# A change to a kernel

A Trainium2 kernel in raw Bass. Each change is traced through the code before it is run; then its result is given, and at the end why.

## The inputs

From the reference program:

~~~python
kernel_name = 'mk_conv_attn_hybrid_d2_conv_nchw512_r4_95f944'
~~~

The reference program's inputs, by name, type and shape:

~~~text
x: float32 [16, 128, 16, 16]
L0_conv_K_w: float32 [49, 128]
L0_conv_K_b: float32 [49]
L0_conv_conv0_w: float32 [128, 128]
L0_conv_conv0_b: float32 [128]
L0_conv_ln_w: float32 [128, 7, 7]
L0_conv_ln_b: float32 [128, 7, 7]
L0_conv_conv1_w: float32 [128, 128]
L0_conv_conv1_b: float32 [128]
L1_ffn_router_w: float32 [128, 8]
L1_ffn_router_b: float32 [8]
L1_ffn_w1: float32 [8, 128, 256]
L1_ffn_b1: float32 [8, 256]
L1_ffn_wg: float32 [8, 256, 256]
L1_ffn_bg: float32 [8, 256]
L1_ffn_wv: float32 [8, 256, 256]
L1_ffn_bv: float32 [8, 256]
L1_ffn_w2: float32 [8, 256, 128]
L1_ffn_b2: float32 [8, 128]
~~~

## The kernel

This version passes the check below. Parts that the changes do not touch are left out, as marked.

~~~python
from contextlib import ExitStack
import numpy as np
import concourse.bass as bass
from concourse import mybir
F32 = mybir.dt.float32
BF16 = mybir.dt.bfloat16
F32R = mybir.dt.float32r
U32 = mybir.dt.uint32
I32 = mybir.dt.int32
ALU = mybir.AluOpType
ACT = mybir.ActivationFunctionType
AX = mybir.AxisListType
P = 128
BATCH, C, SIDE_IN, TAPS = 16, 128, 16, 7
# ... lines 15 to 18 left out
PAIRS = BATCH // 2
CHUNKS = HW // P
TILES = 2 * CHUNKS
PAIR_TOKENS = 2 * HW
TOKENS = BATCH * HW
EXPERTS, HID = 8, 256
# ... lines 25 to 33 left out
ROWS = EXPERTS * REGION + P
ROW = C + 4
# ... lines 36 to 38 left out
def constants():
    k = np.arange(P)
    ident = np.eye(P)
    group = (k[:, None] // GROUP == k[None, :] // GROUP) / GROUP
    mean = np.full((P, P), 1.0 / (C * KK))
    before = (k[:, None] < k[None, :]).astype(np.float64)
# ... lines 45 to 71 left out
def spread(ap, axis, n):
    ap = ap.unsqueeze(axis)
    shape = list(ap.shape)
    shape[axis] = n
    return ap.broadcast_to(shape)
def build(nc, a_in, out):
    ctx = ExitStack()
    def sb(name, shape, dt=F32):
        return ctx.enter_context(nc.sbuf_tensor(name, shape, dt))
    def sem(name):
        return ctx.enter_context(nc.semaphore(name))
    with ctx:
        rows_dram = nc.dram_tensor("rows_dram", (ROWS, ROW), F32, kind="Internal").ap()
        moe_dram = nc.dram_tensor("moe_dram", (2 * TOKENS, C), F32, kind="Internal").ap()
# ... lines 86 to 88 left out
        ident, group_avg, mean_all = cst("ident"), cst("group"), cst("mean")
# ... lines 90 to 95 left out
        before = sb("before", [P, P], BF16)
        ones = sb("ones", [P, P], BF16)
        small = sb("small", [P, a_in["small"].shape[1]])
        kw_t, c0_t, c1_t = small[:, 0:KKP], small[:, 64:192], small[:, 192:320]
# ... lines 100 to 114 stand in the diff
        gn_mv = sb("gn_mv", [P, 2, 2, 2])
# ... lines 116 to 156 left out
        t2 = sb("t2", [P, PAIRS, TILES, C])
        ln2_raw = sb("ln2_raw", [P, TILES, 6])
        ln2_mv = sb("ln2_mv", [P, TILES, 2])
        ln2_var = sb("ln2_var", [P, TILES])
        ln2_rstd = sb("ln2_rstd", [P, TILES])
        row = sb("row", [P, 2, TILES, 2, ROW])
        z2t = sb("z2t", [P, PAIR_TOKENS])
        minus_half = sb("minus_half", [P, TILES])
        iota8 = sb("iota8", [P, EXPERTS])
        dest = sb("dest", [P, PAIRS, TILES, 2], U32)
        logits = sb("logits", [P, TILES, EXPERTS])
# ... lines 168 to 175 left out
        base = sb("base", [P, 2, EXPERTS])
# ... lines 177 to 180 left out
        banks = [ctx.enter_context(nc.psum_tensor(f"bank{i}", [P, 512], F32)) for i in range(8)]
        bank_k, bank_t, bank_b, bank_o, bank_s0, bank_s1, bank_d0, bank_d1 = banks
# ... lines 183 to 187 left out
        ld_xt = [sem("ld_xt0"), sem("ld_xt1")]
# ... lines 189 to 202 stand in the diff
        pt_psum, pt_done, fraw_psum, fraw_done = sem("pt_psum"), sem("pt_done"), sem("fraw_psum"), sem("fraw_done")
# ... lines 204 to 208 left out
        what_psum, zhat_done = sem("what_psum"), sem("zhat_done")
# ... lines 210 to 218 left out
        z2_done, row2_done, z2t_psum, z2t_done = sem("z2_done"), sem("row2_done"), sem("z2t_psum"), sem("z2t_done")
        logit_psum, logits_done = sem("logit_psum"), sem("logits_done")
        route_step = sem("route_step")
# ... lines 222 to 235 stand in the diff
            return min(max(i - stage + 1, 0), PAIRS)
        N, A, B, D, E = 0, 1, 2, 4, 5
        CC = 3
        expert_rounds = [1, 2, 3, 4, 5, 6, PAIRS + 3, PAIRS + 4]
        def experts_through(i):
            return sum(r <= i for r in expert_rounds)
        def expert_in(i):
            return experts_through(i) - 1 if i in expert_rounds else None
        def after(eng, semaphore, count):
            if count > 0:
                eng.wait_ge(semaphore, count)
        with nc.Block() as block:
            @block.sync
            def _(sp):
# ... lines 250 to 252 left out
                def load_w(e):
                    sp.dma_start(wgv[:, e % 2, :, 0:HID],
                                 a_in["wg"][e].rearrange("(h p) f -> p h f", p=P)).then_inc(ld_w[e % 2], 16)
                    sp.dma_start(wgv[:, e % 2, :, HID:2 * HID],
                                 a_in["wv"][e].rearrange("(h p) f -> p h f", p=P)).then_inc(ld_w[e % 2], 16)
                    sp.dma_start(w1t[:, e % 2, :, :],
                                 a_in["w1t"][e].rearrange("(h p) d -> p h d", p=P)).then_inc(ld_w[e % 2], 16)
                load_x(0)
                sp.dma_start(const[:, 0:STARTS["fwd"]], a_in["const"][:, 0:STARTS["fwd"]]).then_inc(ld_c1, 16)
                sp.dma_start(small[:, :], a_in["small"]).then_inc(ld_c1, 16)
                load_x(1)
# ... lines 264 to 272 stand in the diff
                    if p < EXPERTS - 1:
                        reload_w(p)
# ... lines 275 to 293 stand in the diff
                        for k in range(2):
                            pool.indirect_dma_start(
                                rows_dram, bass.IndirectOffsetOnAxis(ap=slot[:, f % 2, 2 * t + k:2 * t + k + 1], axis=0),
                                row[:, f % 2, t, k, :], None).then_inc(sent[f % 2], 16)
                for i in range(rounds):
# ... lines 299 to 312 left out
                    if c is not None:
                        pool.wait_ge(ln_var_done, c + 1)
                        after(pool, z_done, c)
                        pool.tensor_tensor(ln_rstd[:, :], ln_var[:, :], minus_half[:, :], ALU.pow).then_inc(ln_rstd_done, 1)
                    if d is not None:
                        pool.wait_ge(ln2_var_done, d + 1)
                        after(pool, z2_done, d)
                        pool.tensor_tensor(ln2_rstd[:, :], ln2_var[:, :], minus_half[:, :], ALU.pow).then_inc(ln2_rstd_done, 1)
                experts["gpsimd"](pool)
            @block.scalar
            def _(act):
# ... lines 324 to 331 stand in the diff
                    after(act, logit_psum, e)
                    act.activation(z2t[:, :], bank_t[:, :], ACT.Copy).then_inc(z2t_done, 1)
                    act.activation(row[:, e % 2, :, 1, 0:C], row[:, e % 2, :, 0, 0:C], ACT.Copy).then_inc(row2_done, 1)
                for i in range(rounds):
                    n, a, b, c, d, e, _ = stages(i)
                    x = expert_in(i)
                    if a is not None:
                        act.wait_ge(gt_psum, a + 1)
# ... lines 340 to 347 stand in the diff
                        after(act, fcen_done, b)
# ... lines 349 to 391 left out
                    if a is not None:
# ... lines 393 to 400 stand in the diff
                        after(act, conv0_psum, a - 1)
# ... lines 402 to 408 stand in the diff
            def _(dve):
                dve.memset(ones[:, :], 1.0)
                def layer_norm_stats(src, raw, mv, var, stats_step, var_done, p):
# ... lines 412 to 416 left out
                        last = dve.bn_aggr(mv[:, t, :], raw[:, t, :])
# ... lines 418 to 423 stand in the diff
                    dve.tensor_tensor(w_low[:, columns], bank_d0[:, :], w_high[:, columns], ALU.subtract).then_inc(wlow_done, 1)
                def products(c):
# ... lines 426 to 431 left out
                    dve.tensor_tensor(prod[:, 3, :], w[:, 1, :], g[:, 0, :], ALU.mult).then_inc(prod_done, 1)
                def spectrum(c):
# ... lines 434 to 436 left out
                    dve.tensor_tensor(zhat[0:WIDE, 1, :], prod[:, 2, :], prod[:, 3, :], ALU.add).then_inc(zhat_done, 1)
                def rest_products(c):
                    dve.wait_ge(ghat_done, 2 * c + 2)
                    dve.wait_ge(what_psum, 2 * c + 2)
                    dve.tensor_tensor(zhat[0:BOTH, 2:4, :], bank_d1[0:BOTH, :].rearrange("p (r c) -> p r c", r=2),
                                      spread(ghat[0:BOTH, c % 2, 2, :], 1, 2), ALU.mult).then_inc(zhat_done, 1)
                for i in range(rounds):
                    n, a, b, c, d, e, _ = stages(i)
                    x = expert_in(i)
# ... lines 446 to 451 stand in the diff
                        after(dve, fsqs_done, b)
                        dve.tensor_tensor(fcen[:, :, :], f0[:, :, :], spread(bank_b[:, 128:130], 2, KK), ALU.subtract).then_inc(fcen_done, 1)
                    if a is not None:
                        dve.wait_ge(keys_done, a + 1)
                        dve.reduce_max(kmax[:, :], bank_k[:, 0:HW], AX.X).then_inc(key_step, 1)
                    if e is not None:
                        dve.wait_ge(ln2_rstd_done, e + 1)
# ... lines 459 to 475 stand in the diff
                        dve.wait_ge(fcen_done, b + 1)
                        dve.tensor_tensor(flw[:, :, :], fcen[:, :, :], spread(ln_w, 1, 2), ALU.mult).then_inc(flw_done, 1)
# ... lines 478 to 484 left out
                    if n is not None:
                        dve.wait_ge(ld_x[n % 2], 16 * (n // 2 + 1))
                        for s in range(2):
                            last = dve.bn_stats(gn_raw[:, n % 2, s, :], xc[:, n % 2, s * HW:(s + 1) * HW])
# ... lines 489 to 499 stand in the diff
                        after(dve, pt_psum, a)
                        dve.tensor_scalar(kprob[:, :], kexp[:, :], krec[:, 0:1], None, ALU.mult).then_inc(kprob_done, 1)
                    if e is not None:
                        dve.wait_ge(logits_done, e + 1)
# ... lines 504 to 523 left out
                    if b is not None:
                        dve.wait_ge(fvar_psum, b + 1)
                        dve.tensor_scalar(fvar[:, :], bank_b[:, 132:134], EPS, None, ALU.add).then_inc(fvar_done, 1)
                    if e is not None:
                        dve.wait_ge(route_step, 7 * e + 3)
                        dve.tensor_tensor(either[:, :, :], chosen[:, :, 0, :], chosen[:, :, 1, :], ALU.add).then_inc(either_done, 1)
                    if e is not None:
# ... lines 531 to 536 stand in the diff
                        dve.tensor_tensor(gn_dev[:, :], gn_mv[:, n % 2, :, 0], bank_d1[:, 0:2], ALU.subtract).then_inc(gn_step, 1)
                        dve.tensor_copy(gn_mean[:, n % 2, :], bank_d1[:, 0:2])
                        dve.wait_ge(gn_step, 3 * n + 2)
                        dve.tensor_tensor(gn_sq[:, :], gn_dev[:, :], gn_dev[:, :], ALU.mult).then_inc(gn_step, 1)
# ... lines 541 to 596 left out
                    if b is not None:
# ... lines 598 to 601 left out
                        dve.tensor_tensor(filt[:, :, :], bank_b[0:KK, 256:512].rearrange("k (s c) -> k s c", s=2),
                                          spread(c1_b[:, :], 1, 2), ALU.add).then_inc(filt_done, 1)
# ... lines 604 to 614 stand in the diff
                        for t in range(TILES):
                            last = dve.tensor_scalar(z[:, c % 2, t, :], t1[:, c % 2, t, :], ln_mv[:, t, 0:1], ln_rstd[:, t:t + 1],
                                                     ALU.subtract, ALU.mult)
                        last.then_inc(z_done, 1)
                    if d is not None:
# ... lines 620 to 627 left out
                        layer_norm_stats(t2[:, d], ln2_raw, ln2_mv, ln2_var, ln2_step, ln2_var_done, d)
# ... lines 629 to 640 stand in the diff
                pe.wait_ge(ld_c1, 32)
# ... lines 642 to 648 left out
                def router_input(i, e):
                    pe.wait_ge(z2_done, e + 1)
                    after(pe, gt_done, through(i, A))
                    after(pe, qt_done, through(i, D))
                    for t in range(TILES):
# ... lines 654 to 665 stand in the diff
                    after(pe, gt_done, through(i, A))
                    after(pe, z2t_done, through(i - 1, E))
                    after(pe, qt_done, d)
                    for t in range(TILES):
                        h, s = divmod(t, 2)
# ... lines 671 to 681 stand in the diff
                    x = expert_in(i)
                    if a is not None:
# ... lines 684 to 687 left out
                        for h in range(CHUNKS):
                            for s in range(2):
                                last = pe.transpose(bank_t[:, h * 2 * C + s * C:h * 2 * C + (s + 1) * C],
                                                    gbuf[:, a % 2, s * HW + h * P:s * HW + (h + 1) * P], ident)
                        last.then_inc(gt_psum, 1)
                        after(pe, fraw_done, a)
# ... lines 694 to 700 stand in the diff
                        after(pe, filt_done, b)
                        after(pe, pos_done, through(i - 1, E))
                        pe.matmul(bank_b[:, 0:2 * KK], c0_t, fraw[:, b % 2, :, :].rearrange("p s k -> p (s k)"), start=True, stop=True).then_inc(conv0_psum, 1)
                    if c is not None:
                        pe.wait_ge(filt_done, c + 1)
                        if c == 0:
                            pe.wait_ge(ld_c2, 16)
# ... lines 708 to 714 stand in the diff
                                             start=True, stop=True)
                            if r % 2:
                                last.then_inc(what_psum, 1)
                    if b is not None:
                        pe.wait_ge(f0_done, b + 1)
                        pe.matmul(bank_b[:, 128:130], mean_all, fsum[:, :], start=True, stop=True).then_inc(fmean_psum, 1)
                        pe.wait_ge(gt_done, b + 1)
# ... lines 722 to 746 left out
                    if b is not None:
# ... lines 748 to 754 stand in the diff
                        for h in range(CHUNKS):
                            last = pe.transpose(bank_k[:, HW + h * P:HW + (h + 1) * P], kprob[:, h * P:(h + 1) * P], ident)
                        last.then_inc(pt_psum, 1)
# ... lines 758 to 764 stand in the diff
                        after(pe, t2_done, through(i - 1, D))
# ... lines 766 to 804 left out
                    if b is not None:
                        pe.wait_ge(frelu_done, b + 1)
                        after(pe, pos_done, through(i, E))
                        for s in range(2):
                            last = pe.matmul(bank_b[0:KK, 256 + s * C:256 + (s + 1) * C], frelu[:, s, :], c1_t, start=True, stop=True)
# ... lines 810 to 830 stand in the diff
    TURNS = NB // U
# ... lines 832 to 850 left out
    table = sb("table", [1, 2, P], I32)
# ... lines 852 to 864 stand in the diff
    silu = sb("silu", [P, 2, HID])
    gated = sb("gated", [P, 2, HID])
# ... lines 867 to 875 stand in the diff
    S = {n: sem("moe_" + n) for n in names}
    xs_loaded = [sem(f"moe_xs_loaded{u}") for u in range(U)]
    ys_sent = [sem(f"moe_ys_sent{u}") for u in range(U)]
    y_loaded = [sem(f"moe_y_loaded{p}") for p in range(PAIRS)]
# ... lines 880 to 913 left out
    def sync(sp):
# ... lines 915 to 920 left out
        def load(j, u, it, first, last):
            if not first:
                sp.wait_ge(ys_sent[u], 16 * it)
            row0 = sp.value_load(table[0:1, 0, bass.ds(j, 1)], min_val=0, max_val=ZERO)
            sp.dma_start(xs[:, u, :], rows_dram[bass.ds(row0, P), :]).then_inc(xs_loaded[u], 16)
        over_blocks(sp, load)
        for u in range(U):
            sp.wait_ge(ys_sent[u], 16 * TURNS)
        halves = moe_dram.rearrange("(k n p t) c -> k n p (t c)", k=2, n=P, t=TILES)
        for p in range(PAIRS):
            for k, dst in ((0, y_first), (1, y_second)):
# ... lines 932 to 948 stand in the diff
            if not (last and u == U - 1):
# ... lines 950 to 981 stand in the diff
            n[0] += 1
            instruction.then_inc(S["chain"], 1)
            dve.wait_ge(S["chain"], n[0])
        dve.wait_ge(S["consts"], 1)
        dve.wait_ge(S["triangle"], 1)
        dve.wait_ge(g["base_done"], PAIRS)
        dve.tensor_copy(pad_at[:, :], base[0:1, 0, :]).then_inc(S["pad_at_ready"], 1)
# ... lines 989 to 1000 left out
        dve.tensor_tensor(block_row[:, :], start[:, :], channel_rows[:, :], ALU.add).then_inc(S["block_ready"], 1)
# ... lines 1002 to 1028 stand in the diff
            for u in range(U):
                step(turn * U + u, u, turn, turn)
        with dve.Fori(2, TURNS - 1) as it:
            for u in range(U):
# ... lines 1033 to 1039 stand in the diff
            dve.wait_ge(y_loaded[p], 16 * 2)
            dve.tensor_tensor(t2[:, p, :, :], t2[:, p, :, :], y_first[:, p, :, :], ALU.add).then_inc(S["sum1_done"], 1)
            dve.wait_ge(S["sum1_done"], p + 1)
            dve.tensor_tensor(y_second[:, p, :, :], t2[:, p, :, :], y_second[:, p, :, :], ALU.add).then_inc(S["sum_done"], 1)
    def tensor(pe):
# ... lines 1045 to 1054 stand in the diff
        def x_transpose(u, it):
# ... lines 1056 to 1064 stand in the diff
            pe.matmul(bank_h[u % 2][:, :], x_low[:, u % 2, :], w_high[:, bass.ds(e * (2 * HID), 2 * HID)], start=False, stop=True).then_inc(S["h_psum"], 1)
        def gated_transpose(j, v):
            pe.wait_ge(S["gated_done"], j + 1)
            for h in range(2):
                last = pe.transpose(bank_g[v][:, h * P:(h + 1) * P], gated[:, v, h * P:(h + 1) * P], ident)
# ... lines 1070 to 1079 stand in the diff
        def step(j, u, it, first, last):
            if first and u == 0:
# ... lines 1082 to 1097 left out
            if not (first and u < 2):
                down(j - 2, u % 2, known[u - 2])
        over_blocks(pe, step)
        gated_transpose(NB - 1, (NB - 1) % 2)
# ... lines 1102 to 1108 stand in the diff
    f = {k: np.asarray(v) for k, v in inputs.items()}
    x = f["x"].reshape(BATCH, C, HW)
    small = np.zeros((P, 428), np.float32)
# ... lines 1112 to 1120 left out
    bgv = np.concatenate([f["L1_ffn_bg"].reshape(EXPERTS, 2, P), f["L1_ffn_bv"].reshape(EXPERTS, 2, P)], 1)
# ... lines 1122 to 1145 left out
~~~

## The check

Each version is built for the chip and then run in the instruction-level simulator with its race detector on. The run must end, and the outputs must be finite and agree with the reference within bounds. A version can fail by a data race, a semaphore race, a deadlock, NaN or inf, wrong values, a read of memory that it has not written, or a refusal by the build. The simulator fills memory that was never written with NaN and refuses most reads of bytes that still belong to an earlier tile.

## Change 1, to the kernel above

~~~diff
--- before.py
+++ after.py
@@ -100,15 +100,20 @@
         router_w, ln_w, ln_b = small[:, 320:328], small[:, 328:377], small[:, 377:426]
         key_b, c0_b = small[:, 426:427], small[:, 427:428]
         c1_b = sb("c1_b", [KK, C])
-        router_b = sb("router_b", [P, EXPERTS])
+        router_b = sb("router_b", [1, EXPERTS])
+        router_0 = sb("router_0", [P, EXPERTS])
+        router_d = sb("router_d", [P, EXPERTS])
         w1t = sb("w1t", [P, 2, 2, C])
+        w1d = sb("w1d", [P, 2, C])
         wgv = sb("wgv", [P, 2, 2, 2 * HID])
         b1c = sb("b1c", [P, EXPERTS * 2])
         bgv = sb("bgv", [P, EXPERTS * 4])
+        bgt = sb("bgt", [EXPERTS * 4, P])
+        bg_row = sb("bg_row", [1, 2, 2 * HID])
         w_high = sb("w_high", [P, EXPERTS * 2 * HID], F32R)
         w_low = sb("w_low", [P, EXPERTS * 2 * HID], F32R)
         w2_all = sb("w2_all", [P, EXPERTS * 2 * C])
-        b2 = sb("b2", [EXPERTS, C])
+        b2_all = sb("b2_all", [P, EXPERTS * C])
         xc = sb("xc", [P, 2, PAIR_TOKENS])
         xt = sb("xt", [P, PAIRS, TILES, C])
         gn_raw = sb("gn_raw", [P, 2, 2, 6])
@@ -189,14 +194,17 @@
         ld_w = [sem("ld_w0"), sem("ld_w1")]
         ld_bias = sem("ld_bias")
         ld_c1b, ld_router = sem("ld_c1b"), sem("ld_router")
-        ld_w2 = sem("ld_w2")
+        ld_w2, ld_b2 = sem("ld_w2"), sem("ld_b2")
+        ld_bg = [sem("ld_bg0"), sem("ld_bg1")]
+        router_sub, router_done = sem("router_sub"), sem("router_done")
+        bgt_psum, bgt_done = sem("bgt_psum"), sem("bgt_done")
         const_ready = sem("const_ready")
         iota_ready = sem("iota_ready")
         gn_step = sem("gn_step")
         gn_mv_done, gn_avg, gn_e2_done = sem("gn_mv_done"), sem("gn_avg"), sem("gn_e2_done")
         gn_avg2, gn_var_done, gn_rstd_done, g_done = sem("gn_avg2"), sem("gn_var_done"), sem("gn_rstd_done"), sem("g_done")
         wmul_psum, whigh_done, wlow_done = sem("wmul_psum"), sem("whigh_done"), sem("wlow_done")
-        wbias_psum, wbias_done = sem("wbias_psum"), sem("wbias_done")
+        wdiff_done, wbias_done = sem("wdiff_done"), sem("wbias_done")
         keys_done, gt_psum, gt_done = sem("keys_done"), sem("gt_psum"), sem("gt_done")
         key_step = sem("key_step")
         kshift_done, kexp_done, krec_done, kprob_done = sem("kshift_done"), sem("kexp_done"), sem("krec_done"), sem("kprob_done")
@@ -222,14 +230,12 @@
         lshift_done, lexp_done, either_done = sem("lshift_done"), sem("lexp_done"), sem("either_done")
         rank_psum, base_done, pos_done, row_done = sem("rank_psum"), sem("base_done"), sem("pos_done"), sem("row_done")
         sent = [sem("sent0"), sem("sent1")]
-        bias_col = sb("bias_col", [P, EXPERTS * 4])
         STAGES = 7
         rounds = PAIRS + STAGES - 1
-        B2_ROUND = PAIRS + 3
         experts = expert_programs(sb, sem, out, dict(
-            rows_dram=rows_dram, moe_dram=moe_dram, ident=ident, ones=ones, iota8=iota8, base=base, bias_col=bias_col,
-            b2=b2, w_high=w_high, w_low=w_low, w2_all=w2_all, t2=t2, first=xt, banks=banks, sent=sent, ld_w2=ld_w2,
-            minus_half=minus_half, base_done=base_done, iota_ready=iota_ready, wbias_done=wbias_done, z2t_done=z2t_done))
+            rows_dram=rows_dram, moe_dram=moe_dram, ident=ident, iota8=iota8, base=base,
+            b2_all=b2_all, w_high=w_high, w_low=w_low, w2_all=w2_all, t2=t2, first=xt, banks=banks, sent=sent, ld_w2=ld_w2, ld_b2=ld_b2,
+            minus_half=minus_half, base_done=base_done, iota_ready=iota_ready, wlow_done=wlow_done, z2t_done=z2t_done))
         def stages(i):
             return [p if 0 <= p < PAIRS else None for p in range(i, i - STAGES, -1)]
         def through(i, stage):
@@ -264,9 +270,17 @@
                 load_w(0)
                 sp.dma_start(const[:, STARTS["fwd"]:CONST_COLS], a_in["const"][:, STARTS["fwd"]:CONST_COLS]).then_inc(ld_c2, 16)
                 load_w(1)
+                def load_bg(e):
+                    sp.dma_start(bg_row[0:1, e % 2, :].rearrange("o (r f) -> o r f", f=P),
+                                 bgt[4 * e:4 * e + 4, :]).then_inc(ld_bg[e % 2], 16)
+                sp.wait_ge(bgt_done, 1)
+                load_bg(0)
+                load_bg(1)
                 def reload_w(x):
-                    sp.wait_ge(wbias_psum, x - 1)
+                    sp.wait_ge(wmul_psum, x - 1)
                     load_w(x)
+                    sp.wait_ge(wbias_done, x - 1)
+                    load_bg(x)
                 for p in range(2, PAIRS):
                     sp.wait_ge(g_done, p - 1)
                     load_x(p)
@@ -275,19 +289,21 @@
                     if p < 2 + PAIRS // 2:
                         sp.dma_start(xt[:, 2 * p - 4:2 * p - 2], a_in["xt"][:, 2 * p - 4:2 * p - 2]).then_inc(ld_xt[p % 2], 16)
                 sp.dma_start(w2_all[:, :], a_in["w2"]).then_inc(ld_w2, 16)
+                sp.dma_start(b2_all[:, :], a_in["b2"].rearrange("e c -> (e c)").partition_broadcast(P)).then_inc(ld_b2, 16)
                 reload_w(EXPERTS - 1)
                 experts["sync"](sp)
             @block.gpsimd
             def _(pool):
                 pool.memset(minus_half[:, :], -0.5)
                 pool.memset(row[:, :, :, :, C:ROW], 0.0)
+                pool.memset(row[:, :, :, 0, 0:1], 1.0).then_inc(iota_ready, 1)
                 pool.iota(iota8[:, :], pattern=[[1, EXPERTS]], base=0, channel_multiplier=0,
                           allow_small_or_imprecise_dtypes=True).then_inc(iota_ready, 1)
                 pool.iota(base[:, 0, :], pattern=[[REGION, EXPERTS]], base=0, channel_multiplier=0,
                           allow_small_or_imprecise_dtypes=True).then_inc(iota_ready, 1)
                 pool.iota(dest[:, :, :, :], pattern=[[TILES, PAIRS], [1, TILES], [TOKENS, 2]],
                           base=0, channel_multiplier=PAIRS * TILES).then_inc(iota_ready, 1)
-                pool.wait_ge(iota_ready, 3)
+                pool.wait_ge(iota_ready, 4)
                 experts["constants"](pool)
                 def dispatch(f, tiles):
                     for t in tiles:
@@ -324,8 +340,8 @@
                 act.dma_start(b1c[:, :], a_in["b1c"]).then_inc(ld_bias, 16)
                 act.dma_start(bgv[:, :], a_in["bgv"]).then_inc(ld_bias, 16)
                 act.dma_start(c1_b[:, :], a_in["c1_b"].partition_broadcast(KK)).then_inc(ld_c1b, 16)
-                act.dma_start(router_b[:, :], a_in["router_b"].partition_broadcast(P)).then_inc(ld_router, 16)
-                act.dma_start(b2[:, :], a_in["b2"]).then_inc(ld_w2, 16)
+                act.dma_start(router_b[:, :], a_in["router_b"].partition_broadcast(1)).then_inc(ld_router, 16)
+                act.dma_start(router_0[:, :], a_in["small"][0, 320:320 + EXPERTS].partition_broadcast(P)).then_inc(ld_router, 16)
                 act.wait_ge(ld_c1, 32)
                 def router_input(e):
                     act.wait_ge(z2t_psum, e + 1)
@@ -340,8 +356,8 @@
                         after(act, fraw_psum, a - 1)
                         after(act, ghat_psum, 2 * (a - 1))
                         act.activation(gt[:, a % 2, :, :].rearrange("p h c -> p (h c)"), bank_t[:, :], ACT.Copy).then_inc(gt_done, 1)
-                    if x is not None and c is None and a is not None:
-                        act.wait_ge(wmul_psum, x + 1)
+                    if x is not None and b is None and a is not None:
+                        act.wait_ge(wbias_done, x + 1)
                         act.activation(w_high[:, x * 2 * HID:(x + 1) * 2 * HID], bank_d0[:, :], ACT.Copy).then_inc(whigh_done, 1)
                     if b is not None:
                         act.wait_ge(conv0_psum, b + 1)
@@ -393,8 +409,8 @@
                         act.wait_ge(pt_psum, a + 1)
                         after(act, fraw_psum, a)
                         act.activation(pt[:, :, :].rearrange("p h k -> p (h k)"), bank_k[:, HW:2 * HW], ACT.Copy).then_inc(pt_done, 1)
-                    if x is not None and c is not None and a is not None:
-                        act.wait_ge(wmul_psum, x + 1)
+                    if x is not None and b is not None and a is not None:
+                        act.wait_ge(wbias_done, x + 1)
                         act.activation(w_high[:, x * 2 * HID:(x + 1) * 2 * HID], bank_d0[:, :], ACT.Copy).then_inc(whigh_done, 1)
                     if a is not None:
                         act.wait_ge(fraw_psum, a + 1)
@@ -402,7 +418,7 @@
                         act.activation(fraw[:, a % 2, :, :], bank_k[:, 0:2 * KKP].rearrange("p (s k) -> p s k", s=2)[:, :, 0:KK],
                                        ACT.Copy).then_inc(fraw_done, 1)
                     if x is not None and a is None:
-                        act.wait_ge(wmul_psum, x + 1)
+                        act.wait_ge(wbias_done, x + 1)
                         act.activation(w_high[:, x * 2 * HID:(x + 1) * 2 * HID], bank_d0[:, :], ACT.Copy).then_inc(whigh_done, 1)
                 experts["scalar"](act)
             @block.vector
@@ -418,6 +434,18 @@
                     last.then_inc(stats_step, 1)
                     dve.wait_ge(stats_step, 2 * p + 2)
                     dve.tensor_scalar(var[:, :], mv[:, :, 1], EPS, None, ALU.add).then_inc(var_done, 1)
+                def weight_differences(x):
+                    if x == 0:
+                        dve.wait_ge(ld_bias, 32)
+                    dve.wait_ge(ld_w[x % 2], 48 * (x // 2 + 1))
+                    after(dve, wmul_psum, x)
+                    dve.tensor_copy(w1d[:, :, 0], b1c[:, 2 * x:2 * x + 2])
+                    dve.tensor_tensor(w1d[:, :, 1:C], w1t[:, x % 2, :, 1:C],
+                                      w1t[:, x % 2, :, 0:1].broadcast_to([P, 2, C - 1]), ALU.subtract).then_inc(wdiff_done, 1)
+                def weight_bias(x):
+                    dve.wait_ge(wmul_psum, x + 1)
+                    dve.wait_ge(ld_bg[x % 2], 16 * (x // 2 + 1))
+                    dve.tensor_tensor(bank_d0[0:1, :], bank_d0[0:1, :], bg_row[:, x % 2, :], ALU.add).then_inc(wbias_done, 1)
                 def low_part(x):
                     columns = slice(x * 2 * HID, (x + 1) * 2 * HID)
                     dve.wait_ge(whigh_done, x + 1)
@@ -446,6 +474,10 @@
                     if i == 1:
                         dve.wait_ge(ld_c1, 32)
                         dve.tensor_copy(before[:, :], cst("before")).then_inc(const_ready, 1)
+                        dve.wait_ge(ld_router, 32)
+                        dve.tensor_tensor(router_d[:, :], router_w, router_0[:, :], ALU.subtract).then_inc(router_sub, 1)
+                        dve.wait_ge(router_sub, 1)
+                        dve.tensor_copy(router_d[0:1, :], router_b[:, :]).then_inc(router_done, 1)
                         experts["triangle"](dve)
                     if b is not None:
                         dve.wait_ge(fmean_psum, b + 1)
@@ -459,17 +491,17 @@
                         if e >= 2:
                             dve.wait_ge(sent[e % 2], 16 * 2 * TILES * (e // 2))
                         for t in range(TILES):
-                            last = dve.tensor_scalar(row[:, e % 2, t, 0, 0:C], t2[:, e, t, :], ln2_mv[:, t, 0:1], ln2_rstd[:, t:t + 1],
+                            last = dve.tensor_scalar(row[:, e % 2, t, 0, 1:C], t2[:, e, t, 1:C], ln2_mv[:, t, 0:1], ln2_rstd[:, t:t + 1],
                                                      ALU.subtract, ALU.mult)
                         last.then_inc(z2_done, 1)
-                    if i == B2_ROUND:
-                        experts["b2_parts"](dve)
                     if a is not None:
                         dve.wait_ge(key_step, 2 * a + 1)
                         dve.tensor_tensor(ksum_b[:, :], kmax[:, :], key_b, ALU.add).then_inc(key_step, 1)
                         dve.wait_ge(key_step, 2 * a + 2)
                         after(dve, kexp_done, a)
                         dve.tensor_tensor(kshift[:, :], key_b, ksum_b[:, :], ALU.subtract).then_inc(kshift_done, 1)
+                    if x is not None and b is None and a is not None:
+                        weight_bias(x)
                     if c is not None:
                         products(c)
                     if b is not None:
@@ -489,11 +521,9 @@
                         last.then_inc(gn_step, 1)
                     if e is not None:
                         if e == 0:
-                            dve.wait_ge(iota_ready, 3)
-                            dve.wait_ge(ld_router, 16)
+                            dve.wait_ge(iota_ready, 4)
                         dve.wait_ge(logit_psum, e + 1)
-                        dve.tensor_tensor(logits[:, :, :], bank_b[:, 0:32].rearrange("p (t e) -> p t e", t=TILES),
-                                          spread(router_b[:, :], 1, TILES), ALU.add).then_inc(logits_done, 1)
+                        dve.tensor_copy(logits[:, :, :].rearrange("p t e -> p (t e)"), bank_b[:, 0:TILES * EXPERTS]).then_inc(logits_done, 1)
                         dve.tensor_copy(row[:, e % 2, :, :, C + 1:C + 2].bitcast(U32), dest[:, e, :, :].rearrange("p t (k o) -> p t k o", o=1))
                     if a is not None:
                         dve.wait_ge(krec_done, a + 1)
@@ -531,6 +561,8 @@
                         dve.wait_ge(lexp_done, e + 1)
                         dve.reduce_sum(lsum[:, :], lexp[:, :, :], AX.X).then_inc(route_step, 1)
                     if x is not None and a is not None:
+                        if b is not None:
+                            weight_bias(x)
                         low_part(x)
                     if n is not None:
                         dve.wait_ge(gn_avg, n + 1)
@@ -604,11 +636,6 @@
                     if e is not None:
                         dve.wait_ge(route_step, 7 * e + 7)
                         dve.tensor_copy(slot[:, e % 2, :], slotf[:, :]).then_inc(row_done, 1)
-                    if x is not None and a is not None:
-                        if x == 0:
-                            dve.wait_ge(ld_bias, 32)
-                        dve.wait_ge(wbias_psum, x + 1)
-                        dve.tensor_tensor(bias_col[:, 4 * x:4 * x + 4], bank_d1[:, 8:12], bgv[:, 4 * x:4 * x + 4], ALU.add).then_inc(wbias_done, 1)
                     if c is not None:
                         dve.wait_ge(ln_rstd_done, c + 1)
                         after(dve, attn_psum, c - 1)
@@ -629,12 +656,13 @@
                     if e == PAIRS - 1:
                         experts["tables"](dve)
                     if x is not None and a is None:
+                        weight_bias(x)
                         low_part(x)
-                    if x is not None and a is None:
-                        if x == 0:
-                            dve.wait_ge(ld_bias, 32)
-                        dve.wait_ge(wbias_psum, x + 1)
-                        dve.tensor_tensor(bias_col[:, 4 * x:4 * x + 4], bank_d1[:, 8:12], bgv[:, 4 * x:4 * x + 4], ALU.add).then_inc(wbias_done, 1)
+                    if i == 0:
+                        dve.wait_ge(bgt_psum, 1)
+                        dve.tensor_copy(bgt[:, :], bank_b[0:EXPERTS * 4, 0:P]).then_inc(bgt_done, 1)
+                    if expert_in(i + 1) is not None:
+                        weight_differences(expert_in(i + 1))
                 experts["vector"](dve)
             @block.tensor
             def _(pe):
@@ -654,12 +682,14 @@
                         last = pe.transpose(bank_t[:, t * P:(t + 1) * P], row[:, e % 2, t, 0, 0:C], ident)
                     last.then_inc(z2t_psum, 1)
                 def router(i, e):
+                    if e == 0:
+                        pe.wait_ge(router_done, 1)
                     pe.wait_ge(z2t_done, e + 1)
                     after(pe, fcen_done, through(i, B))
                     after(pe, filt_done, through(i - 1, B))
                     after(pe, pos_done, e)
                     for t in range(TILES):
-                        last = pe.matmul(bank_b[:, t * EXPERTS:(t + 1) * EXPERTS], z2t[:, t * P:(t + 1) * P], router_w, start=True, stop=True)
+                        last = pe.matmul(bank_b[:, t * EXPERTS:(t + 1) * EXPERTS], z2t[:, t * P:(t + 1) * P], router_d[:, :], start=True, stop=True)
                     last.then_inc(logit_psum, 1)
                 def features_of_z(i, d):
                     pe.wait_ge(z_done, d + 1)
@@ -671,11 +701,11 @@
                         last = pe.transpose(bank_t[:, s * HW + h * P:s * HW + (h + 1) * P], z[:, d % 2, t, :], ident)
                     last.then_inc(zt_psum, 1)
                 def expert_weights(i, x):
-                    pe.wait_ge(ld_w[x % 2], 48 * (x // 2 + 1))
+                    pe.wait_ge(wdiff_done, x + 1)
                     after(pe, prod_done, through(i, CC))
                     after(pe, wlow_done, x)
                     for h in range(2):
-                        last = pe.matmul(bank_d0[:, :], w1t[:, x % 2, h, :], wgv[:, x % 2, h, :], start=(h == 0), stop=(h == 1))
+                        last = pe.matmul(bank_d0[:, :], w1d[:, h, :], wgv[:, x % 2, h, :], start=(h == 0), stop=(h == 1))
                     last.then_inc(wmul_psum, 1)
                 for i in range(rounds):
                     n, a, b, c, d, e, _ = stages(i)
@@ -694,7 +724,7 @@
                         for s in range(2):
                             last = pe.matmul(bank_k[s * KKP:(s + 1) * KKP, 0:HW], kw_t, gbuf[:, a % 2, s * HW:(s + 1) * HW], start=True, stop=True)
                         last.then_inc(keys_done, 1)
-                    if x is not None and c is None and a is not None:
+                    if x is not None and b is None and a is not None:
                         expert_weights(i, x)
                     if b is not None:
                         pe.wait_ge(fraw_done, b + 1)
@@ -708,7 +738,6 @@
                         after(pe, prod_done, c)
                         after(pe, zhat_done, 2 * c)
                         after(pe, wlow_done, experts_through(i - 1))
-                        after(pe, wbias_done, experts_through(i - 1))
                         for r in range(4):
                             last = pe.matmul(bank_d[r // 2][0:tile_rows[r], r % 2 * 2 * C:(r % 2 + 1) * 2 * C],
                                              tapf[0:KK, tile_cols[r]], filt[:, :, :].rearrange("k s c -> k (s c)"),
@@ -748,7 +777,7 @@
                         pe.wait_ge(fsqs_done, b + 1)
                         after(pe, logits_done, through(i, E))
                         pe.matmul(bank_b[:, 132:134], mean_all, fsqs[:, :], start=True, stop=True).then_inc(fvar_psum, 1)
-                    if x is not None and c is not None and a is not None:
+                    if x is not None and b is not None and a is not None:
                         expert_weights(i, x)
                     if a is not None:
                         pe.wait_ge(kprob_done, a + 1)
@@ -758,7 +787,6 @@
                     if n is not None:
                         pe.wait_ge(gn_mv_done, n + 1)
                         after(pe, zhat_done, 2 * through(i, CC))
-                        after(pe, wbias_done, experts_through(i - 1))
                         pe.matmul(bank_d1[:, 0:2], group_avg, gn_mv[:, n % 2, :, 0], start=True, stop=True).then_inc(gn_avg, 1)
                     if c is not None:
                         pe.wait_ge(zhat_done, 2 * (c + 1))
@@ -810,21 +838,16 @@
                         last.then_inc(filt_psum, 1)
                     if x is not None and a is None:
                         expert_weights(i, x)
-                    if x is not None:
-                        after(pe, gn_var_done, through(i, N))
-                        after(pe, zhat_done, 2 * through(i, CC))
-                        if x == 0:
-                            pe.wait_ge(ld_bias, 32)
-                        for q in range(4):
-                            for h in range(2):
-                                last = pe.matmul(bank_d1[:, 8 + q:9 + q], wgv[:, x % 2, h, q * P:(q + 1) * P], b1c[:, 2 * x + h:2 * x + h + 1],
-                                                 start=(h == 0), stop=(h == 1))
-                        last.then_inc(wbias_psum, 1)
+                    if i == 0:
+                        pe.wait_ge(ld_bias, 32)
+                        pe.transpose(bank_b[0:EXPERTS * 4, 0:P], bgv[:, :], ident).then_inc(bgt_psum, 1)
+                    if i == 1:
+                        pe.wait_ge(bgt_done, 1)
                 experts["tensor"](pe)
 def expert_programs(sb, sem, out, g):
-    rows_dram, moe_dram, ident, ones, banks = g["rows_dram"], g["moe_dram"], g["ident"], g["ones"], g["banks"]
+    rows_dram, moe_dram, ident, banks = g["rows_dram"], g["moe_dram"], g["ident"], g["banks"]
     iota8, base, w_high, w_low, w2_all, t2, y_first = g["iota8"], g["base"], g["w_high"], g["w_low"], g["w2_all"], g["t2"], g["first"]
-    bias_col, b2 = g["bias_col"], g["b2"]
+    b2_all = g["b2_all"]
     E, NB, U = EXPERTS, BLOCKS, UNROLL
     NTHR = TOKENS // P
     ZERO = EXPERTS * REGION
@@ -852,13 +875,6 @@
     pad_at = sb("pad_at", [1, E], I32)
     pad_row = sb("pad_row", [P, ROW])
     warm = sb("warm", [P, 1])
-    def parts_of(name, rows):
-        return sb(f"{name}_rest", [rows, 2, P]), sb(f"{name}_part", [rows, 3, P], BF16)
-    bias_full = sb("bias_full", [4 * E, P])
-    bias_rest, bias_part = parts_of("bias", 4 * E)
-    b2_rest, b2_part = parts_of("b2", E)
-    bias_rows = sb("bias_rows", [3, E * 2 * HID], BF16)
-    b2_rows = sb("b2_rows", [3, E * C], BF16)
     xs = sb("xs", [P, U, ROW])
     x_high = sb("x_high", [P, 2, P], F32R)
     x_low = sb("x_low", [P, 2, P], F32R)
@@ -867,9 +883,9 @@
     gatedt = sb("gatedt", [P, 2, HID])
     ys = sb("ys", [P, U, C])
     y_second = w_high.bitcast(F32)[:, :].rearrange("p (b t c) -> p b t c", b=PAIRS, t=TILES)
-    bank_k, bank_t = banks[0:2]
+    bank_k = banks[0]
     bank_x, bank_h, bank_g, bank_y = banks[0:2], banks[2:4], banks[4:6], banks[6:8]
-    names = ("consts triangle pads_sent zeros_sent pad_at_ready bias_psum bias_copied b2_ready bias_ready bias_sent chain bias_chain "
+    names = ("consts triangle pads_sent zeros_sent pad_at_ready chain "
              "block_ready table_psum table_ready "
              "xt_psum xhigh_done xlow_done h_psum silu_done gated_done gt_psum gt_done y_psum ys_done "
              "sending sum1_done sum_done stored").split()
@@ -932,17 +948,14 @@
                 sp.dma_start(dst[:, p, :, :].rearrange("n t c -> n (t c)"), halves[k, :, p]).then_inc(y_loaded[p], 16)
         sp.wait_ge(S["stored"], 16 * PAIRS)
     def scalar(act):
-        act.wait_ge(S["b2_ready"], 1)
-        for k in range(3):
-            act.dma_start(b2_rows[k:k + 1, :].rearrange("o (r f) -> o r f", f=P), b2_part[:, k, :]).then_inc(S["bias_sent"], 16)
         write_pads(act, range(E // 2, E))
-        act.wait_ge(S["bias_ready"], 1)
-        for k in range(3):
-            act.dma_start(bias_rows[k:k + 1, :].rearrange("o (r f) -> o r f", f=P), bias_part[:, k, :]).then_inc(S["bias_sent"], 16)
         act.activation(warm[:, :], g["minus_half"][:, 0:1], ACT.Silu)
         def high_part(j, v):
             act.wait_ge(S["xt_psum"], j + 1)
             act.activation(x_high[:, v, :], bank_x[v][:, 0:P], ACT.Copy).then_inc(S["xhigh_done"], 1)
+        def gatedt_copy(j, v):
+            act.wait_ge(S["gt_psum"], j + 1)
+            act.activation(gatedt[:, v, :], bank_g[v][:, 0:HID], ACT.Copy).then_inc(S["gt_done"], 1)
         def step(j, u, it, first, last):
             if first and u == 0:
                 high_part(0, 0)
@@ -950,32 +963,16 @@
                 high_part(j + 1, (u + 1) % 2)
             act.wait_ge(S["h_psum"], j + 1)
             act.activation(silu[:, u % 2, :], bank_h[u % 2][:, 0:HID], ACT.Silu).then_inc(S["silu_done"], 1)
+            if not (first and u == 0):
+                gatedt_copy(j - 1, (u - 1) % 2)
         over_blocks(act, step)
+        gatedt_copy(NB - 1, (NB - 1) % 2)
         for p in range(PAIRS):
             act.wait_ge(S["sum_done"], p + 1)
             act.dma_start(out[:, p], y_second[:, p, :, :]).then_inc(S["stored"], 16)
     def triangle(dve):
-        dve.wait_ge(g["iota_ready"], 3)
+        dve.wait_ge(g["iota_ready"], 4)
         dve.tensor_tensor(upto[:, :, :], spread(iota8[:, :], 2, E), spread(iota8[:, :], 1, E), ALU.is_ge).then_inc(S["triangle"], 1)
-    def b2_parts(dve):
-        bias_parts(dve, b2, b2_rest, b2_part, 0, S["b2_ready"])
-    def bias_parts(dve, full, rest, part, steps, ready):
-        n = [steps]
-        def then(instruction):
-            n[0] += 1
-            instruction.then_inc(S["bias_chain"], 1)
-            dve.wait_ge(S["bias_chain"], n[0])
-        if full is b2:
-            dve.wait_ge(g["ld_w2"], 32)
-        else:
-            dve.wait_ge(S["bias_psum"], 1)
-            dve.tensor_copy(bias_full[:, :], bank_t[0:4 * E, 0:P]).then_inc(S["bias_copied"], 1)
-            dve.wait_ge(S["bias_copied"], 1)
-        then(dve.tensor_copy(part[:, 0, :], full[:, :]))
-        then(dve.tensor_tensor(rest[:, 0, :], full[:, :], part[:, 0, :], ALU.subtract))
-        then(dve.tensor_copy(part[:, 1, :], rest[:, 0, :]))
-        then(dve.tensor_tensor(rest[:, 1, :], rest[:, 0, :], part[:, 1, :], ALU.subtract))
-        dve.tensor_copy(part[:, 2, :], rest[:, 1, :]).then_inc(ready, 1)
     def tables(dve):
         n = [0]
         def then(instruction):
@@ -1002,27 +999,27 @@
     def vector(dve):
         dve.wait_ge(S["table_psum"], 1)
         dve.tensor_copy(table[:, :, :].rearrange("o r j -> o (r j)"), bank_k[0:1, 0:2 * P]).then_inc(S["table_ready"], 1)
-        bias_parts(dve, bias_full, bias_rest, bias_part, 4, S["bias_ready"])
+        dve.wait_ge(g["ld_b2"], 16)
         def low_part(j, v):
             dve.wait_ge(S["xhigh_done"], j + 1)
             dve.tensor_tensor(x_low[:, v, :], bank_x[v][:, 0:P], x_high[:, v, :], ALU.subtract).then_inc(S["xlow_done"], 1)
-        def gatedt_copy(j, v):
-            dve.wait_ge(S["gt_psum"], j + 1)
-            dve.tensor_copy(gatedt[:, v, :], bank_g[v][:, 0:HID]).then_inc(S["gt_done"], 1)
+        def expert_of(j):
+            return dve.value_load(table[0:1, 1, bass.ds(j, 1)], min_val=0, max_val=E - 1)
         def scale(j, u, it, first_use):
+            e = expert_of(j)
             dve.wait_ge(S["y_psum"], j + 1)
             if not first_use:
                 dve.wait_ge(ys_sent[u], 16 * it)
-            dve.tensor_scalar(ys[:, u, :], bank_y[u % 2][:, 0:C], xs[:, u, C:C + 1], None, ALU.mult).then_inc(S["ys_done"], 1)
+            dve.scalar_tensor_tensor(ys[:, u, :], b2_all[:, bass.ds(e * C, C)], xs[:, u, C:C + 1], bank_y[u % 2][:, 0:C],
+                                     ALU.mult, ALU.add).then_inc(S["ys_done"], 1)
         def step(j, u, it, turn):
             if turn == 0 and u == 0:
                 low_part(0, 0)
             if not (turn == 3 and u == U - 1):
                 low_part(j + 1, (u + 1) % 2)
-            if not (turn == 0 and u < 1):
-                gatedt_copy(j - 1, (u - 1) % 2)
             dve.wait_ge(S["silu_done"], j + 1)
-            dve.tensor_tensor(gated[:, u % 2, :], bank_h[u % 2][:, HID:2 * HID], silu[:, u % 2, :], ALU.mult).then_inc(S["gated_done"], 1)
+            dve.scalar_tensor_tensor(gated[:, u % 2, :], bank_h[u % 2][:, HID:2 * HID], xs[:, u, C:C + 1], silu[:, u % 2, :],
+                                     ALU.mult, ALU.mult).then_inc(S["gated_done"], 1)
             if not (turn == 0 and u < 2):
                 scale(j - 2, (u - 2) % U, it if u >= 2 else it - 1, turn == 0 or (turn == 1 and u < 2))
         for turn in range(2):
@@ -1033,7 +1030,6 @@
                 step(it * U + u, u, it, 2)
         for u in range(U):
             step((TURNS - 1) * U + u, u, TURNS - 1, 3)
-        gatedt_copy(NB - 1, 1)
         scale(NB - 2, U - 2, TURNS - 1, False)
         scale(NB - 1, U - 1, TURNS - 1, False)
         for p in range(PAIRS):
@@ -1045,10 +1041,9 @@
         pe.wait_ge(S["block_ready"], 1)
         pe.transpose(bank_k[0:1, 0:P], block_row[:, :], ident)
         pe.transpose(bank_k[0:1, P:2 * P], block_expert[:, :], ident).then_inc(S["table_psum"], 1)
-        pe.wait_ge(g["wbias_done"], E)
+        pe.wait_ge(g["wlow_done"], E)
         pe.wait_ge(g["z2t_done"], PAIRS)
-        pe.transpose(bank_t[0:4 * E, 0:P], bias_col[:, :], ident).then_inc(S["bias_psum"], 1)
-        pe.wait_ge(S["bias_sent"], 16 * 6)
+        pe.wait_ge(g["ld_w2"], 16)
         pe.wait_ge(S["table_ready"], 1)
         def expert_of(j):
             return pe.value_load(table[0:1, 1, bass.ds(j, 1)], min_val=0, max_val=E - 1)
@@ -1056,9 +1051,8 @@
             pe.wait_ge(xs_loaded[u], 16 * (it + 1))
             pe.transpose(bank_x[u % 2][:, 0:P], xs[:, u, 0:C], ident).then_inc(S["xt_psum"], 1)
         def hidden_high(j, u, e):
-            pe.matmul(bank_h[u % 2][:, :], ones[0:3, :], bias_rows[:, bass.ds(e * (2 * HID), 2 * HID)], start=True, stop=False)
             pe.wait_ge(S["xhigh_done"], j + 1)
-            pe.matmul(bank_h[u % 2][:, :], x_high[:, u % 2, :], w_high[:, bass.ds(e * (2 * HID), 2 * HID)], start=False, stop=False)
+            pe.matmul(bank_h[u % 2][:, :], x_high[:, u % 2, :], w_high[:, bass.ds(e * (2 * HID), 2 * HID)], start=True, stop=False)
             pe.matmul(bank_h[u % 2][:, :], x_high[:, u % 2, :], w_low[:, bass.ds(e * (2 * HID), 2 * HID)], start=False, stop=False)
         def hidden_low(j, u, e):
             pe.wait_ge(S["xlow_done"], j + 1)
@@ -1070,10 +1064,9 @@
             last.then_inc(S["gt_psum"], 1)
         def down(j, v, e):
             pe.wait_ge(S["gt_done"], j + 1)
-            pe.matmul(bank_y[v][:, 0:C], ones[0:3, :], b2_rows[:, bass.ds(e * C, C)], start=True, stop=False)
             for h in range(2):
                 last = pe.matmul(bank_y[v][:, 0:C], gatedt[:, v, h * P:(h + 1) * P], w2_all[:, bass.ds(e * (2 * C) + h * C, C)],
-                                 start=False, stop=(h == 1))
+                                 start=(h == 0), stop=(h == 1))
             last.then_inc(S["y_psum"], 1)
         known = {}
         carried = [pe.alloc_register(f"carried{k}") for k in range(3)]
@@ -1102,7 +1095,7 @@
         down(NB - 2, NB % 2, known[U - 2])
         down(NB - 1, (NB - 1) % 2, known[U - 1])
     return {"constants": constants_, "gpsimd": gpsimd, "sync": sync, "scalar": scalar, "triangle": triangle,
-            "b2_parts": b2_parts, "tables": tables, "vector": vector, "tensor": tensor}
+            "tables": tables, "vector": vector, "tensor": tensor}
 def kernel(**inputs):
     import concourse.bacc as bacc
     from concourse.bass_utils import run_bass_kernel_spmd
~~~

### Trace

1. Hunks, in order.
   - SBUF: `router_b` shrinks. `router_0`, `router_d`, `w1d`, `bgt`, `bg_row`, `b2_all` are new, and `b2`, `bias_col` and the bias part buffers go.
   - Semaphores: `ld_b2`, `ld_bg`, `router_*`, `bgt_*`, `wdiff_done` come; `wbias_psum` and six moe names go.
   - SP: `load_bg`; `reload_w` waits on `wmul_psum` and `wbias_done`.
   - Pool: column 0 of `row` is set to 1.0; `iota_ready` reaches 4.
   - ACT: `w_high` copies wait on `wbias_done`; `gatedt_copy` arrives.
   - DVE: `weight_differences`, `weight_bias`, `router_d`, `z2` on columns 1:C; `scale` and `gated` become `scalar_tensor_tensor`; `gatedt_copy` leaves.
   - PE: `w1d`, `router_d`, the `bgv` transpose into bank_b; bias matmuls removed.

2. Algebra: is column 0 usable for the bias? Layer-normed channels sum to zero, so subtracting channel 0's weight row from every row leaves the product unchanged, and column 0 multiplies a zero row. That row is replaced by the bias, and column 0 of `row` by 1.0. The router does the same through `router_d[0:1]`. Values agree up to rounding.

3. Who writes column 0 before PE reads `row[..., 0, 0:C]`? The pool memset, with an increment of `iota_ready`. Four increments come from pool, and `triangle` makes DVE wait for 4 in round 1, long before `z2_done`. ACT's `row2` copy follows `z2t_psum`. Ordered.

4. Space and operands. Added: 1024 + 512 + 4096 + 4096 + 64 B per partition. Removed: 8192 + 2048 and several smaller ones. The total shrinks. `weight_bias` has one PSUM and one SBUF input and writes fp32 to PSUM. Both new `scalar_tensor_tensor` calls have one PSUM tensor each, so the limit the Trainium skill gives (at most one PSUM tensor input on VectorE) holds.

5. Bias transpose. PE at the end of round 0 waits `ld_bias` 32 and writes bank_b[0:32, 0:128]; DVE copies to `bgt`; PE waits `bgt_done` at the end of round 1, and conv0 first uses bank_b for b=0 in round 2. SP's `load_bg(0)` waits `bgt_done`, which needs only round 0 work. No cycle.

6. Weight pipeline. Experts fall in rounds 1..6, 11, 12. x=0: differences at the end of round 0, matmul early in round 1, `weight_bias(0)` after kshift, then ACT, then `low_part`. x=3 in round 4: differences at the end of round 3 need `ld_w[1]` 96, from `reload_w(3)`, which waits `wmul_psum` 2 from round 2. x=7: differences at the end of round 11 wait `wmul_psum` 7, issued by PE in round 11. `w1d` is rewritten only after `after(dve, wmul_psum, x)`. `bg_row[x%2]` is refilled after `wbias_done` x-1, so x-2 has been read. These close.

7. Removed PE waits on `gn_var_done` and `zhat_done`: they guarded the bias matmuls into bank_d1 columns 8:12, which are removed. The next gn matmul keeps its own `zhat_done` wait.

8. DVE's `expert_of` loads `table`, which DVE itself wrote, with no direct wait on `table_ready`. PE waits `table_ready` before any x_transpose, and DVE waits `xhigh_done` before its first `scale`. Ordered.

9. Expert loop after `gatedt_copy` moves to ACT: which DVE waits and orders left with it?
   - `gated[j%2]` rewritten at j against transpose j-2: `silu_done` j+1 follows ACT's `gatedt_copy(j-2)`, which waited `gt_psum` j-1. Closed.
   - `gatedt[(j-1)%2]` rewritten by ACT against `down(j-3)`: `gt_psum` j is incremented by a PE instruction issued after `down(j-3)`, and the Trainium skill (tensor engine) states that matmuls complete in program order. Closed.

10. `bank_y` is written by PE in `down(j)` and read by DVE in `scale(j)`; the next writer of the same bank is `down(j+2)`. `down` itself waits only `S["gt_done"]`. Before, gt_done j+1 came from DVE in step j+1, or in the tail after the last step, and so carried DVE's program order. Now it comes from ACT, which waits only on `gt_psum`. What orders `scale(j)` before `down(j+2)` now?
   Middle trip, PE step j: `down(j-2)` overwrites the bank that `scale(j-4)` read. DVE ran `scale(j-4)` in step j-2, before gated(j-1). The loop's transpose lines are partly left out, but the tail transposes NB-1 after the loop, so the loop has got to j-1 by step j. If that transpose stands ahead of `down(j-2)`, its `gated_done` j wait covers the read.

11. Tail, printed whole: `gated_transpose(NB - 1, ...)`, `down(NB - 2, ...)`, `down(NB - 1, ...)`. `down(NB-2)` needs `scale(NB-4)`, run in DVE step NB-2 before gated(NB-1); the wait on `gated_done` NB closes it. `down(NB-1)` overwrites bank_y[(NB-1)%2], whose last reader is `scale(NB-3)`. DVE's step NB-1 issues `gated` with `gated_done` first, and only then `scale(j - 2)` = `scale(NB-3)`. So `gated_done` NB precedes that read.
   The remaining chain is `gated_done` NB, transpose, `gt_psum` NB, ACT's `gatedt_copy(NB-1)`, `gt_done` NB, `down(NB-1)`. None of it contains `scale(NB-3)`, and `down(NB-2)` adds only gt_done NB-1. The old tail had `gatedt_copy(NB - 1, 1)` on DVE after the whole last step, hence after `scale(NB-3)`; that line is the one deleted.

12. Could another semaphore bring the order back? PE waits neither `ys_done` nor `ys_sent` in the printed tail, and ACT's tail waits only `gt_psum` before incrementing. With NB=4k and U even, both accesses fall on bank_y[1], columns 0:C, all partitions. The PE write with start=True and the DVE read are unordered, and the Trainium skill (PSUM) says such a pair in one bank and quadrant is a collision that the hardware does not arbitrate.

13. Weighing: the front-end pipeline, the router and the DMAs close, and no deadlock was found, since ACT's added wait depends only on gated values whose silu was issued earlier. The missing edge at `down(NB-1)` against `scale(NB-3)` does not depend on schedule. A race detector would be expected to report it even if, by timing, DVE usually reads first. Forecast: a data race on bank_y in the tail.

Verdict before the run: it fails with a data race (chance of passing: 17 in 100).

### Result

The version failed with a data race.

~~~text
PsumBankConflict: PSUM bank conflict (core 0): PE WRITE(bank7) and the earlier DVE READ(bank7) both use PSUM bank 7, partitions 0-31, and nothing orders them: the earlier instruction is DVE instruction #955 and engine PE is only synchronized with DVE instructions through #954.
Prior Instruction I-4422 : DVE TensorScalarPtr out=[dt.float32@ys_set+1152:[[1536, 128], [1, 128]]] in=[dt.float32@b2_all_set:R[DVE_tmp_4427][[1024, 128], [1, 128]], dt.float32@xs_set+1316:[[1584, 128], [1, 1]], dt.float32@bank7_set:[[512, 128], [1, 128]]] op0=AluOpType.mult reverse0=False op1=AluOpType.add reverse1=False apply_transpose=False is_tensor_scalar_addr=False is_scalar_tensor_tensor=True is_tensor_tensor_scan=False negate_second_output=False  update:S[moe_ys_done]++1
Current Instruction I-7132 :  PE Matmult out=[dt.float32@bank7_set:[[512, 128], [1, 128]]] in=[dt.float32@w2_all_set:R[PE_tmp_7130][[2048, 128], [1, 128]], dt.float32@gatedt_set+256:[[512, 128], [1, 128]]] start_tensor_calc=True stop_tensor_calc=False tile_size=(128, 128) tile_position=(0, 0) 
~~~

## Trying a fix

Steps 11 and 12 found this: DVE #955 is `scale(NB-3)` (`xs` offset 1316 = 9*132+128), #954 is `gated(NB-1)`, and I-7132 is `down(NB-1)` on bank7. PE must wait for `ys_done` NB-2; earlier `down` calls stay covered by `gated_done`.

~~~diff
--- before.py
+++ after.py
@@ -1094,4 +1094,5 @@
         gated_transpose(NB - 1, (NB - 1) % 2)
         down(NB - 2, NB % 2, known[U - 2])
+        pe.wait_ge(S["ys_done"], NB - 2)
         down(NB - 1, (NB - 1) % 2, known[U - 1])
     return {"constants": constants_, "gpsimd": gpsimd, "sync": sync, "scalar": scalar, "triangle": triangle,
~~~

The NB-2th `ys_done` increment belongs to `scale(NB-3)`, so the bank7 read precedes the write. That read needs only `down(NB-3)`, issued earlier, so no cycle arises. Later increments follow the counted ones on DVE. The risks are a left-out use of `ys_done` that changes its count, and a value or final-phase fault hidden behind the race; the traced algebra and ordering make both unlikely. Chance of passing: 88 in 100.

The patched version passed the check.

The run confirms that the tail wait cures the race; the patched version was not run on a chip. One sentence before the run says too little: `scale(NB-3)` needs more than `down(NB-3)`. It also waits for `ys_sent[u]`, which stands for stores of earlier turns, and it follows `gated(NB-1)` on DVE. None of these needs `down(NB-1)`, so the new wait still closes no cycle. `NB - 2` is the smallest count that covers `scale(NB-3)`, so no extra order is added and nothing of the change is given up. The offset 1316 gives only slot 9, which recurs every turn; the cure places it in the last. That `gated_done` covers the `down` calls in the loop rests on left-out lines, though the run met no race there.

## Why change 1 failed

A matmul that overwrites a PSUM bank must be ordered after the bank's last reader. By the Trainium skill's page on PSUM, a matmul write and a VectorE read of one bank and quadrant at once give an error and wrong read data, so a chip is exposed. Whether they overlap there was not run. Before the change, DVE program order put `scale(NB-3)` ahead of its own `gatedt_copy(NB - 1, 1)`, so `gt_done` carried the read's order.

The trace in hindsight. The forecast before the first run was right. Step 11 decided it, and step 12 rightly finds no other semaphore that restores the order.

Step 9's `gatedt` point and step 10 rested on left-out lines of the PE loop. The patched version adds only a tail wait and passes, so the simulator met no such race in the loop. It also met no fault in the weight pipeline or the router of steps 2 to 8. No second fault showed.

To carry over. When a PSUM evacuation moves from one engine to another, list the earlier reads on the old engine that its semaphore also covered by program order. Check each bank's next matmul against them, in the tail after the loop as well.
